# A change to a kernel

A Trainium2 kernel in raw Bass. Each change is traced through the code before it is run; then its result is given, and at the end why.

## The inputs

From the reference program:

~~~python
kernel_name = 'mk_xattn_ffn_d1_seqx_r4_7fadb3'
~~~

The reference program's inputs, by name, type and shape:

~~~text
x: float32 [4, 512, 512]
ctx_2048: float32 [4, 512, 512]
itok_BxS_0_1023: int32 [4, 512]
L0_xattn_W_kvc: float32 [512, 128]
L0_xattn_W_dq: float32 [512, 192]
L0_xattn_W_uq: float32 [192, 2048]
L0_xattn_W_qr: float32 [192, 1024]
L0_xattn_W_uk: float32 [128, 2048]
L0_xattn_W_kr: float32 [128, 64]
L0_xattn_W_uv: float32 [128, 2048]
L0_xattn_W_o: float32 [2048, 512]
L0_ffn_gate_w: float32 [2048, 512]
L0_ffn_gate_b: float32 [2048]
L0_ffn_val_w: float32 [2048, 512]
L0_ffn_val_b: float32 [2048]
L0_ffn_out_w: float32 [512, 2048]
L0_ffn_out_b: float32 [512]
~~~

## The kernel

This version passes the check below. Parts that the changes do not touch are left out, as marked.

~~~python
from contextlib import ExitStack
import numpy as np
import concourse.bass as bass
from concourse import mybir
ALU = mybir.AluOpType
ACT = mybir.ActivationFunctionType
AX = mybir.AxisListType
F32 = mybir.dt.float32
BF16 = mybir.dt.bfloat16
F16 = mybir.dt.float16
I32 = mybir.dt.int32
U32 = mybir.dt.uint32
P = 128
BATCH, LQ, LK, DM = 4, 512, 512, 512
H, HD, ROPE, KVC, QC = 16, 128, 64, 128, 192
HID = 2048
LOOKBACK = 8
NARROW = 96
NEG = -1e30
EPS = 1e-5
SCALE = float(1.0 / np.sqrt(HD + ROPE).astype(np.float32))
MAGIC = 12582912.0
TOK = BATCH * LQ
T = TOK // P
KD = DM // P
NG = 4
GH = H // NG
FC = 4
FK = HID // P
# ... lines 30 to 37 left out
def build(nc, x, ctxT, itok, itokT, cs, cosn, sinn, wkvc, wdq, uqT, ukT, uvT, wo, qr, kr, gate, val, outw,
          gate_b, val_b, out_b, y):
    WMAX = LK // P
    ctx = ExitStack()
    with ctx:
        def sb(name, shape, dt=F32):
            return ctx.enter_context(nc.sbuf_tensor(name, shape, dt))
        def sem(name):
            return ctx.enter_context(nc.semaphore(name))
        bank = [ctx.enter_context(nc.psum_tensor(f"bank{n}", [P, 512], F32)) for n in range(8)]
        ps_s = bank[0:2]
        ps_pt, ps_ol = bank[2:4]
        ps_qa, ps_qb = bank[4:6]
        ps_out, ps_prep = bank[6:8]
        kv_bank = (ps_s[0], ps_qa)
        uqk_banks = ((ps_qa, ps_qb), (ps_s[0], ps_s[1]))
        vo_banks = (ps_s[0], ps_s[1], ps_pt, ps_out)
        ps_g, ps_v, ps_tr = bank[0:2], bank[2:4], bank[4:6]
        ps_o, ps_xt = bank[6:8]
        x_all = sb("x_all", [P, T, DM])
        kv_cT = sb("kv_cT", [P, TOK])
        kropeT = sb("kropeT", [P, TOK])
        identf = sb("identf", [P, P])
        identb = sb("identb", [P, P], BF16)
        identh = sb("identh", [P, P], F16)
# ... lines 63 to 68 stand in the diff
        gpos_i = early[:, 0:16].bitcast(I32)
        lpos_i = early[:, 16:32].bitcast(I32)
        bpos_i = early[:, 32:48].bitcast(I32)
        bpos = early[:, 48:64]
        key_c = early[:, 64:80]
        rank = early[:, 80:96]
        val_c = early[:, 96:112].bitcast(F16).rearrange("p (t n) -> p t n", n=2)
        bad = early[:, 128:192].rearrange("p (n t) -> p n t", n=4)
        seg_s = sb("seg_s", [P, T])
        idx = sb("idx", [P, T], I32)
        idx_b = sb("idx_b", [P, T], I32)
        idx_cs = sb("idx_cs", [P, 1], I32)
        idx_y = sb("idx_y", [P, 1], I32)
        base = sb("base", [P, T])
        off_i = sb("off_i", [P, T], I32)
        flag = sb("flag", [P, 1])
        flag_i = sb("flag_i", [P, 1], I32)
        seg_hi = {1: sb("seg_hi1", [P, T]), WMAX: seg_s}
        seg_lo = {1: sb("seg_lo1", [P, T]), WMAX: sb("seg_lo4", [P, T])}
        asum = sb("asum", [P, NM, WCH])
        asum1 = sb("asum1", [P, NM])
        gam = sb("gam", [P, NM])
        xf = x_all[:, :, :].rearrange("p t n -> p (t n)")
        seg_r = xf[:, 0:2048].bitcast(I32)
# ... lines 93 to 136 left out
        csT = sb("csT", [P, 2, P])
        cs_sb = sb("cs_sb", [P, 2 * P])
        win = sb("win", [P, 4 * LK])
        qr_in = win[:, LK:4 * LK]
# ... lines 141 to 149 left out
        def key_windows(W):
            KB, HU = NARROW if W == 1 else P, GH // W
            KW, at = W * KB, W * P
            kwin = win[:, 0:KW]
            krz = win[:, at:at + 2 * KW].rearrange("p (n k) -> p n k", n=2)
            kvwin = win[0:KB, 3 * at:4 * at].bitcast(F16).rearrange("p (s w n) -> p s w n", s=2, w=W)
            wide = win[:, 2 * LK:4 * LK].rearrange("p (r j n) -> p r j n", r=2, j=GH)
            ol = [(wide[:, n, :, :].rearrange("p j n -> p (j n)") if W == 1 else ol_few[:, n, :])
                  .bitcast(F16).rearrange("p (s j n) -> p s j n", s=2, j=GH // W) for n in range(2)]
            return KB, KW, kwin, krz, kvwin, ol
        mask4 = sb("mask", [P, LK], BF16)
# ... lines 161 to 167 left out
        ql = [sb(f"ql{n}", [P, GH, P]) for n in range(2)]
        wkvc_sb = ql[0]
        kr_sb = ql[1]
        qrt = [sb(f"qrt{n}", [P, GH // 2, P]) for n in range(2)]
# ... lines 172 to 184 left out
        maskt4 = sb("maskt", [P, LK], BF16)
# ... lines 186 to 189 left out
        names = """const_ld seg_ld ctx_ld0 ctx_ld1 ctx_ld2 ctx_ld3 kvw_ld uw_ld vow_ld x0_ld x_ld qw_ld cs_ld st_ld bias_ld stored
            pool_const zeros sort_step onehot_ready perm_ps idx_ready seg_ready edge_ps
            flag_ready cs_idx y_idx kv_ps kv_ev kr_ps kr_mul kr_ready uqk_ps uqk_ev vo_ps vo_ev
            sc_done pt_done pv_done ql_done qr_done op_done xt_done qc_done kt_done
            max_done sub_done sum_done rec_done ol_ready rope_ab out_added win_copied mask_parts
# ... lines 195 to 200 left out
            squared squared_too sum_step tot_ps scale_step qr_hi qr_parts uqk_hi vo_hi qc_hi ol_hi
            s_ready h_ready mh_part mh_done gh_done rh_done sh_done hr_done
            hq_ready tr_done hqT_ready o_done so_ready xb_ready y_ready""".split()
        S = {n: sem(n) for n in names}
        block = ctx.enter_context(nc.Block())
        @block.sync
        def _(sp):
# ... lines 208 to 210 left out
            sp.dma_start(pr_all[:, 1, :], sinn).then_inc(S["const_ld"], 16)
            sp.dma_start(wkvc_sb[:, :, :], wkvc.rearrange("(k p) n -> p k n", p=P)).then_inc(S["kvw_ld"], 16)
            sp.dma_start(kr_sb[:, 0:2, :], kr).then_inc(S["kvw_ld"], 16)
# ... lines 214 to 227 left out
            def pieces(c):
                for m, w in enumerate((gate, val, outw)):
                    sp.dma_start(stage[:, m, :], w[bass.ds(c, 1)].rearrange("o p n -> (o p) n")).then_inc(S["st_ld"], 16)
# ... lines 231 to 251 left out
        def _(pe):
            def latent_keys(b):
                pe.wait_ge(S[f"ctx_ld{b}"], 16)
                wait(pe, S["kv_ev"], b - 1)
                for k in range(KD):
                    mm = nc.tensor.matmul(kv_bank[b % 2][:, :], wkvc_sb[:, k, :], ctx_sb[:, b, k, :],
                                          start=(k == 0), stop=(k == KD - 1))
                mm.then_inc(S["kv_ps"], 1)
            pe.wait_ge(S["kvw_ld"], 32)
            latent_keys(0)
            for b in range(BATCH):
# ... lines 263 to 265 left out
                for r in range(4):
                    for q in range(4):
                        mm = nc.tensor.matmul(ps_ol[:, 2 * (4 * b + r):2 * (4 * b + r) + 2], onehot[:, b % 2, q, r * P:(r + 1) * P],
                                              val_c[:, 4 * b + q, :], start=(q == 0), stop=(q == 3))
                mm.then_inc(S["perm_ps"], 1)
                pe.wait_ge(S["kv_ev"], b + 1)
                wait(pe, S["kr_mul"], 2 * b)
                nc.tensor.matmul(ps_s[1][:, :], kr_sb[:, 0, :], kv_cT[:, b * LK:(b + 1) * LK], start=True, stop=True)
                nc.tensor.matmul(ps_pt[:, :], kr_sb[:, 1, :], kv_cT[:, b * LK:(b + 1) * LK],
                                 start=True, stop=True).then_inc(S["kr_ps"], 1)
            def query_product(g):
                wait(pe, S["uqk_ev"], 2 * (g - 1))
                a, b = uqk_banks[g % 2]
                half = 64 * (g // 2)
                for j in range(GH):
# ... lines 281 to 283 left out
                    mm = nc.tensor.matmul(b[half:half + 64, j * P:(j + 1) * P], uqT_sb[:, h, P:QC], ukT_sb[:, h, :],
                                          start=True, stop=True)
                mm.then_inc(S["uqk_ps"], 1)
            def turn_x(i):
                wait(pe, S["kv_ready"], i)
                pe.wait_ge(S["xn_ready"], i + 1)
                for k in range(KD):
                    mm = nc.tensor.transpose(ps_prep[:, k * P:(k + 1) * P], xn[:, k * P:(k + 1) * P], identf[:, :])
                mm.then_inc(S["xt_done"], 1)
# ... lines 293 to 306 left out
            pe.wait_ge(S["zeros"], 1)
            pe.wait_ge(S["uw_ld"], 32)
            query_product(0)
            totals(0, slice(1, 5))
# ... lines 311 to 313 left out
            for n in range(2):
                mm = nc.tensor.matmul(ps_ol[:, 32 + n * T:32 + (n + 1) * T], sel[:, n, :], seg_s[:, :], start=True, stop=True)
            mm.then_inc(S["edge_ps"], 1)
# ... lines 317 to 323 left out
            totals(1, slice(0, 1))
# ... lines 325 to 332 left out
            def phase1(W):
                NU, HU = NG * W, GH // W
                KB, KW, kwin, krz, kvwin, ol = key_windows(W)
                mask = mask4[:, 0:KW]
                scores_read = S["exp_done" if W == 1 else "sub_done"]
                def turn_keys(i):
                    pe.wait_ge(S["qc_ready"], i + 1)
                    for w in range(W):
                        mm = nc.tensor.transpose(ps_prep[0:KB, w * P:(w + 1) * P], kwin[:, w * KB:(w + 1) * KB], identf[:, :])
                    mm.then_inc(S["kt_done"], 1)
                def project(i, g):
# ... lines 344 to 346 left out
                    for j in range(GH):
                        h = g * GH + j
                        o = ps_qa[:, j * P:(j + 1) * P]
                        for w, q in ((0, 0), (0, 1), (1, 0)):
                            nc.tensor.matmul(o, uqk1[:, w, h, :], qcs[:, 0, q, :], start=(w + q == 0), stop=False)
                        nc.tensor.matmul(o, uqk2h[:, h, :], qcs[:, 1, 1, :], start=False, stop=False)
                        mm = nc.tensor.matmul(o, uqk2l[:, h % 8, :], qcs[:, 1 + h // 8, 0, :], start=False, stop=True)
                    mm.then_inc(S["ql_done"], 1)
                    wait(pe, S["rope_ab"], G)
                    for j in range(GH // 2):
                        c = g * GH // 2 + j
                        o = ps_qb[:, j * P:(j + 1) * P]
                        for w, q in ((0, 0), (0, 1), (1, 0)):
                            nc.tensor.matmul(o, qr1[:, w, c, :], qcs[:, 0, q, :], start=(w + q == 0), stop=False)
                        nc.tensor.matmul(o, qr2h[:, c, :], qcs[:, 1, 1, :], start=False, stop=False)
                        mm = nc.tensor.matmul(o, qr2l[:, c % 4, :], qcs[:, 1 + c // 4, 0, :], start=False, stop=True)
                    mm.then_inc(S["qr_done"], 1)
                def scores(i, u):
                    U, g, s = i * NU + u, u // W, u % W
                    G = i * NG + g
                    wait(pe, scores_read, U - 1)
                    if s == 0:
                        pe.wait_ge(S["ql_ready"], G + 1)
                        pe.wait_ge(S["qr_ready"], G + 1)
                    if u == 0:
                        pe.wait_ge(S["win_ready"], i + 1)
# ... lines 373 to 383 stand in the diff
                    wait(pe, S["pt_ready"], U)
                    for k in range(8):
                        mm = nc.tensor.transpose(ps_pt[0:KB, :].bitcast(F16)[:, k * P:(k + 1) * P],
                                                 psplit[:, k // 4, k % 4 * KB:(k % 4 + 1) * KB], identh[:, :])
                    mm.then_inc(S["pt_done"], 1)
                def mix(U, i):
                    pe.wait_ge(S["pt_ready"], U + 1)
                    pe.wait_ge(S["kv_ready"], i + 1)
                    wait(pe, S["ol_ready"], U)
                    probs = ptT[0:KB, :].rearrange("p (s j w n) -> p s j w n", s=2, j=HU, w=W)
                    for w in range(W):
                        for k, q in ((0, 0), (0, 1), (1, 0)):
                            mm = nc.tensor.matmul(ps_ol[:, 0:HU * P], kvwin[:, k, w, :], probs[:, q, :, w, :],
                                                  start=(w + k + q == 0), stop=(w == W - 1 and k == 1))
                    mm.then_inc(S["pv_done"], 1)
                def out_proj(U, i, u):
                    pe.wait_ge(S["ol_ready"], U + 1)
                    if u == 0:
                        wait(pe, S["out_added"], i)
                    for j in range(HU):
                        h = u * HU + j
                        for w, q in ((0, 0), (0, 1), (1, 0)):
                            mm = nc.tensor.matmul(ps_out[:, :], ol[u % 2][:, q, j, :], vo[:, h, w, :],
                                                  start=(h + w + q == 0), stop=(h == H - 1 and w == 1))
                    mm.then_inc(S["op_done"], 1)
# ... lines 409 to 430 left out
                pe.wait_ge(S["qr_parts"], 1)
# ... lines 432 to 472 left out
            def turn_h(t, pieces):
                for j in pieces:
                    pe.wait_ge(S["hq_ready"], 2 * t + 1 + j // 2)
                    wait(pe, S["hqT_ready"], 4 * t + max(j - 1, 0))
                    for k in range(4):
                        mm = nc.tensor.transpose(ps_tr[j % 2][:, 0:256].bitcast(BF16)[:, k * P:(k + 1) * P],
                                                 hq[:, (4 * j + k) * P:(4 * j + k + 1) * P], identb[:, :])
                    mm.then_inc(S["tr_done"], 1)
            def down(t, pieces):
                wait(pe, S["y_ready"], t)
                for k in pieces:
                    if k % 4 == 0:
                        pe.wait_ge(S["hqT_ready"], 4 * t + k // 4 + 1)
                    mm = nc.tensor.matmul(ps_o[:, :], hqT[:, k, :], tern_o[:, k, :], start=(k == 0), stop=(k == FK - 1))
                if k == FK - 1:
                    mm.then_inc(S["o_done"], 1)
# ... lines 489 to 519 left out
        def _(act):
# ... lines 521 to 524 left out
            def q_out(i):
# ... lines 526 to 529 left out
                for rows, n in ((slice(0, P), 0), (slice(0, 64), 1), (slice(64, P), 2)):
# ... lines 531 to 533 left out
                nc.scalar.activation(csT[:, :, :], ps_prep[:, 2 * P:4 * P].rearrange("p (k n) -> p k n", k=2),
                                     ACT.Identity, scale=undo[:, 2:3]).then_inc(S["qc_hi"], 1)
            count = [0]
            def square(src, side, n, columns=None):
                for c in columns or range(0, src.shape[1], 1024):
                    w = min(1024, src.shape[1] - c)
# ... lines 540 to 543 left out
            def keys_copy(b):
                act.wait_ge(S["kv_ps"], b + 1)
                nc.scalar.copy(kv_cT[:, b * LK:(b + 1) * LK], kv_bank[b % 2][:, :]).then_inc(S["kv_ev"], 1)
            keys_copy(0)
            keys_copy(1)
            act.wait_ge(S["zeros"], 1)
# ... lines 550 to 560 left out
            for g in range(NG):
                act.wait_ge(S["uqk_ps"], g + 1)
                half = 64 * (g // 2)
# ... lines 564 to 566 left out
                for to in (0, 64):
                    ins = nc.scalar.activation(uqk2h[to:to + 64, g * GH:(g + 1) * GH, :],
                                               b[half:half + 64, :].rearrange("p (h n) -> p h n", h=GH),
                                               ACT.Identity, scale=up[half:half + 64, 1:2])
# ... lines 571 to 594 left out
            def phase1(W):
                NU, HU = NG * W, GH // W
                KB, KW, _, _, kvwin, ol = key_windows(W)
                nm, sm = ([r[:, 0:HU] for r in rs] for rs in (nm4, sm4))
# ... lines 599 to 603 left out
                def ql_out(i, g):
# ... lines 605 to 607 left out
                    nc.scalar.activation(ql[g % 2][:, :, :], ps_qa[:, :].rearrange("p (h n) -> p h n", h=GH),
# ... lines 609 to 613 left out
                def ol_high(U, r):
                    act.wait_ge(S["pv_done"], U + 1)
                    wait(act, S["op_done"], U - 1)
                    nc.scalar.copy(ol[r][:, 0, :, :], ps_ol[:, 0:HU * P].rearrange("p (j n) -> p j n", j=HU)).then_inc(S["ol_hi"], 1)
                def p_high(U, r):
                    act.wait_ge(S["p_ready"], U + 1)
                    wait(act, S["pt_done"], U)
                    nc.scalar.copy(psplit[:, 0, 0:HU * KW], pr[r][:, 0:HU * KW]).then_inc(S["p_hi"], 1)
# ... lines 622 to 626 left out
                def sign_w(i, m):
                    c = i - WCH
                    act.wait_ge(S["w_round"], c * NM + m + 1)
                    nc.scalar.activation(tern[:, m, bass.ds(c * WC, WC)], stage[:, m, :], ACT.Sign,
                                         bias=magic[:, 1:2]).then_inc(S["tern_done"], 1)
                def tile(i, first=False, last=False, sums=False, terns=False):
                    for u in range(NU):
# ... lines 634 to 636 left out
                        if W == 1:
                            act.wait_ge(S["nm_done"], U + 1)
                            wait(act, S["p_split"], U - 1)
                            for j in range(HU):
                                ins = nc.scalar.activation(pr[u % 2][:, j * KW:(j + 1) * KW], ps_s[u % 2][:, j * KW:(j + 1) * KW], ACT.Exp,
# ... lines 642 to 655 left out
                        if u % W == 0 and g < NM and sums:
                            if g == 0:
                                act.wait_ge(S["st_ld"], (i + 1) * 16 * NM)
                            nc.scalar.activation(stage[:, g, :], stage[:, g, :], ACT.Abs,
                                                 accum_out=asum[:, g, bass.ds(i, 1)]).then_inc(S["sums_done"], 1)
# ... lines 661 to 725 left out
            with act.Else():
                phase1(WMAX)
            xqT_out(0)
            ffn(0, first=True)
            ffn(1)
            with act.Fori(2, T - 1) as t:
                ffn(t)
            ffn(T - 1, last=True)
            hT_out(T - 1, range(4))
        @block.gpsimd
        def _(pool):
            nc.gpsimd.memset(identf[:, :], 0.0).then_inc(S["pool_const"], 1)
            nc.gpsimd.memset(sel[:, :, :], 0.0).then_inc(S["pool_const"], 1)
            nc.gpsimd.iota(gpos_i, pattern=[[P, T]], base=0, channel_multiplier=1)
            nc.gpsimd.iota(lpos_i, pattern=[[0, BATCH], [P, 4]], base=0, channel_multiplier=1)
            nc.gpsimd.iota(bpos_i, pattern=[[LQ, BATCH], [0, 4]], base=0, channel_multiplier=0)
            nc.gpsimd.iota(lrow_i, pattern=[[1, LQ]], base=0, channel_multiplier=0)
            nc.gpsimd.iota(iota_i, pattern=[[1, LK]], base=0, channel_multiplier=0).then_inc(S["pool_const"], 1)
            pool.wait_ge(S["pool_const"], 3)
            nc.gpsimd.affine_select(out=identf[:, :], in_=identf[:, :], compare_op=ALU.not_equal, fill=1.0, base=0,
                                    pattern=[[-1, P]], channel_multiplier=1).then_inc(S["pool_const"], 1)
            for n in range(2):
                nc.gpsimd.affine_select(out=sel[:, n, :], in_=sel[:, n, :], compare_op=ALU.not_equal, fill=1.0,
                                        base=-n * (P - 1), pattern=[[0, P]], channel_multiplier=1).then_inc(S["pool_const"], 1)
            nc.gpsimd.memset(ones[:, :], 1.0)
            nc.gpsimd.memset(mhalf[:, :], -0.5)
            nc.gpsimd.memset(magic[:, 0:1], MAGIC)
            nc.gpsimd.memset(magic[:, 1:2], -MAGIC)
            nc.gpsimd.memset(ssq[:, :, :, :], 0.0).then_inc(S["pool_const"], 1)
            pool.wait_ge(S["pool_const"], 7)
# ... lines 756 to 762 stand in the diff
                    .then_inc(S["x_ld" if t else "x0_ld"], 16)
            def gather_cs(i):
                wait(pool, S["qc_done"], i)
                nc.gpsimd.tensor_copy(idx_cs[:, :], idx_b[:, bass.ds(i, 1)]).then_inc(S["cs_idx"], 1)
                pool.wait_ge(S["cs_idx"], i + 1)
                nc.gpsimd.tensor_tensor(carry_p[:, :], mhalf[:, :], mhalf[:, :], ALU.add)
                nc.gpsimd.indirect_dma_start(cs_sb[:, :], None, cs, bass.IndirectOffsetOnAxis(ap=idx_cs[:, :].bitcast(U32), axis=0)) \
                    .then_inc(S["cs_ld"], 16)
            def inv_std(i, veps, done):
                pool.wait_ge(veps, i + 1)
                nc.gpsimd.tensor_tensor(rstd[:, :], ve[:, :], mhalf[:, :], ALU.pow).then_inc(done, 1)
            pool.wait_ge(S["idx_ready"], 1)
            gather_x(0)
            gather_cs(0)
            for t in range(1, T):
                gather_x(t)
                if t == T // 2:
                    inv_std(0, S["veps_done"], S["rstd_ready"])
            def phase1(W):
# ... lines 782 to 790 stand in the diff
                    wait(pool, S["sc_done"], (G - 1) * W)
                    nc.gpsimd.tensor_tensor(qrt[g % 2][:, :, :], tA[:, :, :], tB[:, :, :], ALU.add).then_inc(S["qr_ready"], 1)
                def tile(i, last=False):
                    for u in range(NU):
                        U, g = i * NU + u, u // W
                        if W == 1 and g < NG - 1:
                            rope_add(i, g + 1)
                        elif W == 1 and not last:
                            rope_add(i + 1, 0)
                        if last and u == NU - 1:
                            pool.wait_ge(S["ql_done"], T * NG)
                            pool.wait_ge(S["qr_done"], T * NG)
                            pool.wait_ge(S["tern_done"], NM * WCH)
                            nc.gpsimd.memset(projw[:, 0:2048], 0.0)
                            nc.gpsimd.memset(stf[:, 576:640], 0.0).then_inc(S["brow_zero"], 1)
                        pool.wait_ge(S["rec_done"], U + 1)
                        p3 = pr[u % 2][:, 0:HU * KW].rearrange("p (j n) -> p j n", j=HU)
                        nc.gpsimd.tensor_tensor(p3, p3, rc[u % 2][:, :].unsqueeze(2).to_broadcast([P, HU, KW]),
                                                ALU.mult).then_inc(S["p_ready"], 1)
                        if u % W == 0 and W > 1:
                            if g < NG - 1:
                                rope_add(i, g + 1)
                            elif not last:
                                rope_add(i + 1, 0)
# ... lines 815 to 824 left out
            def x_bias(t):
                xt = x_all[:, bass.ds(t, 1), :].rearrange("p o n -> p (o n)")
                nc.gpsimd.tensor_tensor(xt, xt, ob_sb, ALU.add).then_inc(S["xb_ready"], 1)
            def scatter_y(t):
                pool.wait_ge(S["y_ready"], t + 1)
                wait(pool, S["stored"], t * 16)
                nc.gpsimd.tensor_copy(idx_y[:, :], idx[:, bass.ds(t, 1)]).then_inc(S["y_idx"], 1)
                pool.wait_ge(S["y_idx"], t + 1)
                nc.gpsimd.tensor_tensor(carry_p[:, :], mhalf[:, :], mhalf[:, :], ALU.add)
                nc.gpsimd.indirect_dma_start(y, bass.IndirectOffsetOnAxis(ap=idx_y[:, :].bitcast(U32), axis=0),
                                             y_sb, None).then_inc(S["stored"], 16)
            def ffn(t, first=False, last=False):
                if not last:
                    inv_std(t + 1, S["veps2"], S["rstd2"])
                pool.wait_ge(S["xn2"], t + 1)
                x_bias(t)
                if not first:
                    scatter_y(t - 1)
            pool.wait_ge(S["flag_ready"], 1)
            spread = pool.value_load(flag_i[0:1, 0:1], min_val=0, max_val=4 * T)
            with pool.If(spread < 1):
                phase1(1)
            with pool.Else():
                phase1(WMAX)
            pool.wait_ge(S["bias_ld"], 16)
            ffn(0, first=True)
            ffn(1)
            with pool.Fori(2, T - 1) as t:
                ffn(t)
            ffn(T - 1, last=True)
            scatter_y(T - 1)
# ... lines 856 to 861 stand in the diff
            nc.vector.tensor_copy(identh[:, :], identf[:, :])
            nc.vector.tensor_copy(bpos[:, :], bpos_i[:, :])
            nc.vector.tensor_copy(val_c[:, :, 0], gpos_i[:, :])
            dve.wait_ge(S["seg_ld"], 32)
            step = [0]
            def stepped(ins):
                ins.then_inc(S["sort_step"], 1)
                step[0] += 1
                dve.wait_ge(S["sort_step"], step[0])
            stepped(nc.vector.tensor_scalar(val_c[:, :, 1], seg_i[:, :], -1.0, float(LK + LOOKBACK), ALU.max, ALU.min))
            stepped(nc.vector.scalar_tensor_tensor(out=key_c[:, :], in0=val_c[:, :, 1], scalar=float(LQ), in1=lpos_i[:, :],
                                                   op0=ALU.mult, op1=ALU.add))
            stepped(nc.vector.tensor_scalar(key_r, seg_r, -1.0, float(LK + LOOKBACK), ALU.max, ALU.min))
            stepped(nc.vector.scalar_tensor_tensor(out=key_r.rearrange("p (b n) -> p b n", b=BATCH),
                                                   in0=key_r.rearrange("p (b n) -> p b n", b=BATCH), scalar=float(LQ),
                                                   in1=lrow_i.unsqueeze(1).to_broadcast([P, BATCH, LQ]),
                                                   op0=ALU.mult, op1=ALU.add))
            dve.wait_ge(S["const_ld"], 32)
            def sort_batch(b):
                for q in range(4):
                    t = 4 * b + q
                    stepped(nc.vector.tensor_scalar(sort_junk, key_r[:, b * LQ:(b + 1) * LQ], key_c[:, t:t + 1], None,
                                                    ALU.is_lt, ALU.add, accum_out=rank[:, t:t + 1]))
                wait(dve, S["perm_ps"], b - 1)
# ... lines 886 to 889 left out
            for b in range(BATCH):
                if b < BATCH - 1:
                    sort_batch(b + 1)
                kb = slice(b * LK, (b + 1) * LK)
                dve.wait_ge(S["kr_ps"], b + 1)
                nc.vector.tensor_tensor(kropeT[:, kb], ps_s[1][:, :], cosn_sb, ALU.mult).then_inc(S["kr_mul"], 1)
                wait(dve, S["kr_ready"], b)
                nc.vector.tensor_tensor(pt_sb[:, :], ps_pt[:, :], sinn_sb, ALU.mult).then_inc(S["kr_mul"], 1)
                dve.wait_ge(S["kr_mul"], 2 * b + 2)
                nc.vector.tensor_tensor(kropeT[:, kb], kropeT[:, kb], pt_sb[:, :], ALU.add).then_inc(S["kr_ready"], 1)
# ... lines 900 to 910 left out
            def scales(n, columns):
# ... lines 912 to 915 left out
                stepped_s(nc.vector.tensor_tensor(bound[:, 0, a], bound[:, 0, a], bound[:, 1, a], ALU.mult))
                stepped_s(nc.vector.tensor_scalar(bound[:, 0, a], bound[:, 0, a], 1e-30, None, ALU.max))
                stepped_s(nc.vector.tensor_scalar(bexp[:, a], bound[:, 0, a].bitcast(I32), 24, None, ALU.logical_shift_right))
                stepped_s(nc.vector.tensor_scalar(up[:, a].bitcast(I32), bexp[:, a], -float(1 << 23), 204.0 * (1 << 23), ALU.mult, ALU.add))
                stepped_s(nc.vector.tensor_scalar(inv[:, a].bitcast(I32), bexp[:, a], float(1 << 23), 50.0 * (1 << 23), ALU.mult, ALU.add))
            dve.wait_ge(S["squared"], 3 + 2 + 2 + 1 + 2)
            scales(0, slice(1, 5))
            stepped_s(nc.vector.tensor_tensor(undo[:, 1:3], inv[:, 1:3], inv[:, 3:4].to_broadcast([P, 2]), ALU.mult))
# ... lines 924 to 926 left out
            stepped(nc.vector.tensor_scalar(base[:, :], base[:, :], float(LK - NARROW), None, ALU.min))
            nc.vector.tensor_scalar(bad[:, 0, :], least, 0.0, None, ALU.is_lt)
            nc.vector.tensor_scalar(bad[:, 1, :], most, float(LK + LOOKBACK - 1), None, ALU.is_gt)
            stepped(nc.vector.tensor_scalar(bad[:, 3, :], most, float(LK - 1), None, ALU.min))
# ... lines 931 to 939 left out
            def low(dst, src, n, high, rows=slice(0, P)):
                return nc.vector.scalar_tensor_tensor(out=dst, in0=src, scalar=up[rows, n:n + 1], in1=high,
                                                      op0=ALU.mult, op1=ALU.subtract)
            def stats(i, bn, aggr, veps):
                nc.vector.bn_stats(st6[:, :], x_all[:, bass.ds(i, 1), :].rearrange("p o n -> p (o n)")).then_inc(bn, 1)
# ... lines 945 to 949 left out
            def norm(i, rs, done):
                dve.wait_ge(rs, i + 1)
                nc.vector.tensor_scalar(xn[:, :], x_all[:, bass.ds(i, 1), :].rearrange("p o n -> p (o n)"),
                                        mv[:, 0:1], rstd[:, :], ALU.subtract, ALU.mult).then_inc(done, 1)
            def q_low(i):
                dve.wait_ge(S["qc_hi"], i + 1)
                low(qcs[:, 0, 1, :], ps_prep[:, 0:P], 3, qcs[:, 0, 0, :])
                ins = low(qcs[64:P, 1, 1, :], ps_prep[64:P, P:2 * P], 3, qcs[64:P, 2, 0, :], slice(64, P))
                ins.then_inc(S["qc_ready"], 1)
            def square_half(n):
                dve.wait_ge(S["vow_ld"], 32)
                nc.vector.scalar_tensor_tensor(out=ptT, in0=ternf[:, n * 1024:(n + 1) * 1024], scalar=1.0,
                                               in1=ternf[:, n * 1024:(n + 1) * 1024], op0=ALU.mult, op1=ALU.mult,
                                               accum_out=ssq[:, 1, 0, n:n + 1]).then_inc(S["squared_too"], 1)
                dve.wait_ge(S["squared_too"], n - 3)
            for g in range(NG):
                dve.wait_ge(S["uqk_hi"], g + 1)
                rows, hs = slice(64 * (g // 2), 64 * (g // 2) + 64), slice((g % 2) * GH, (g % 2 + 1) * GH)
# ... lines 968 to 982 left out
            dve.wait_ge(S["squared"], 10 + 2 + 4)
            scales(1, slice(0, 1))
            stepped_s(nc.vector.tensor_tensor(undo[:, 0:1], inv[:, 0:1], inv[:, 4:5], ALU.mult))
            dve.wait_ge(S["qr_hi"], 1)
            low(qr1[:, 1, :, :], qr_in[:, 0:1024].rearrange("p (h n) -> p h n", n=P), 2, qr1[:, 0, :, :])
            for at in (0, 64):
                rows, c = slice(at, at + 64), at // 16
                ins = low(qr2l[rows, :, :], qr_in[rows, 1024:1536].rearrange("p (h n) -> p h n", n=P), 2, qr2h[rows, c:c + 4, :], rows)
            ins.then_inc(S["qr_parts"], 1)
            def output_products_low(heads):
                for h in heads:
                    dve.wait_ge(S["vo_hi"], h + 1)
                    low(vo[:, h, 1, :], vo_banks[h % 4][:, :], 0, vo[:, h, 0, :]).then_inc(S["vo_ev"], 1)
            def phase1(W):
                NU, HU = NG * W, GH // W
                KB, KW, kwin, krz, kvwin, ol = key_windows(W)
                mask, maskt = mask4[:, 0:KW], maskt4[:, 0:KW]
                mx, sm, rc, nm = ([r[:, 0:HU] for r in rs] for rs in (mx4, sm4, rc4, nm4))
                def first_key(i):
                    if W == 1:
                        return dve.value_load(off_i[0:1, bass.ds(i, 1)], min_val=0, max_val=TOK - NARROW)
                    return (i // 4) * LK
                def windows(i, off):
# ... lines 1006 to 1013 stand in the diff
                    dve.wait_ge(S["win_copied"], 3 * i + 3)
                    nc.vector.tensor_tensor(mask[:, :], mask[:, :], maskt[:, :], ALU.add).then_inc(S["win_ready"], 1)
                def rope_mul(i, g):
                    G = i * NG + g
                    n = GH // 2
                    dve.wait_ge(S["qr_done"], G + 1)
                    dve.wait_ge(S["qc_ready"], i + 1)
# ... lines 1021 to 1030 stand in the diff
                    nc.vector.tensor_tensor(ol[r][:, 1, :, :], ps_ol[:, 0:HU * P].rearrange("p (j n) -> p j n", j=HU),
                                            ol[r][:, 0, :, :], ALU.subtract).then_inc(S["ol_ready"], 1)
                def keys_low(i):
                    dve.wait_ge(S["kv_hi"], i + 1)
                    low(kvwin[:, 1, :, :], ps_prep[0:KB, 0:W * P].rearrange("p (w n) -> p w n", w=W), 4,
                        kvwin[:, 0, :, :], slice(0, KB)).then_inc(S["kv_ready"], 1)
                def p_low(U, r):
                    dve.wait_ge(S["p_hi"], U + 1)
                    nc.vector.tensor_tensor(psplit[:, 1, 0:HU * KW], pr[r][:, 0:HU * KW], psplit[:, 0, 0:HU * KW], ALU.subtract).then_inc(S["p_split"], 1)
                def add_out(i):
                    dve.wait_ge(S["op_done"], (i + 1) * NU)
                    xt = x_all[:, bass.ds(i, 1), :].rearrange("p o n -> p (o n)")
                    nc.vector.scalar_tensor_tensor(out=xt, in0=ps_out[:, :], scalar=undo[:, 0:1], in1=xt,
                                                   op0=ALU.mult, op1=ALU.add).then_inc(S["out_added"], 1)
                def tile(i, first=False, last=False):
                    for u in range(NU):
                        U, g = i * NU + u, u // W
                        sc3 = ps_s[u % 2][:, 0:HU * KW].rearrange("p (j n) -> p j n", j=HU)
                        p3 = pr[u % 2][:, 0:HU * KW].rearrange("p (j n) -> p j n", j=HU)
                        ends = u == NU - 1 and not last
                        off = first_key(i + 1) if ends else None
                        dve.wait_ge(S["sc_done"], U + 1)
                        nc.vector.tensor_reduce(mx[u % 2][:, :], sc3, AX.X, ALU.max).then_inc(S["max_done"], 1)
                        dve.wait_ge(S["max_done"], U + 1)
                        if W == 1:
                            nc.vector.tensor_scalar(nm[u % 2][:, :], mx[u % 2][:, :], -SCALE, None, ALU.mult).then_inc(S["nm_done"], 1)
                        else:
                            nc.vector.tensor_tensor(p3, sc3, mx[u % 2][:, :].unsqueeze(2).to_broadcast([P, HU, KW]),
                                                    ALU.subtract).then_inc(S["sub_done"], 1)
                        if ends:
                            windows(i + 1, off)
# ... lines 1062 to 1070 left out
                            dve.wait_ge(S["sum_done"], U + 1)
                        nc.vector.reciprocal(rc[u % 2][:, :], sm[u % 2][:, :]).then_inc(S["rec_done"], 1)
                        if u % W == 0 and W > 1:
                            if g < NG - 1:
                                rope_mul(i, g + 1)
                            elif not last:
                                rope_mul(i + 1, 0)
                        if u == 0 and first:
                            dve.wait_ge(S["x_ld"], 16 * (T - 1))
                        if u == 0 and not last:
                            wait(dve, S["xt_done"], i + 1)
                            stats(i + 1, S["bn_done"], S["aggr_done"], S["veps_done"])
                        p_low(U, u % 2)
                        if not (first and u == 0):
                            latent_out(U - 1, (u - 1) % 2)
                        if u == 0:
                            keys_low(i)
                        if u == 1 and not first:
                            add_out(i - 1)
                        if u % W == 0 and g == 2 and not last:
                            q_low(i + 1)
                        if last and u == NU - 1:
                            dve.wait_ge(S["qr_ready"], T * NG)
                            quant_x(0)
# ... lines 1095 to 1102 stand in the diff
                with dve.Fori(1, WCH) as i:
                    tile(i)
                dve.wait_ge(S["sums_done"], NM * WCH)
                nc.vector.tensor_reduce(asum1[:, :], asum[:, :, :], AX.X, ALU.add).then_inc(S["asum_red"], 1)
                dve.wait_ge(S["gam_ps"], 1)
                nc.vector.tensor_scalar(gam[:, :], ps_prep[:, 0:NM], 1.0 / (DM * HID), 1e-5, ALU.mult, ALU.max).then_inc(S["gam_a"], 1)
                dve.wait_ge(S["gam_a"], 1)
                stepb = [0]
                def stepped_b(ins):
                    ins.then_inc(S["bias_step"], 1)
                    stepb[0] += 1
                    dve.wait_ge(S["bias_step"], stepb[0])
                dve.wait_ge(S["b_ld"], 32)
                stepped_b(nc.vector.reciprocal(rgam[:, :], gam[:, :]))
                for m in range(2):
                    stepped_b(nc.vector.tensor_scalar(b_sb[:, m, :], b_sb[:, m, :], rgam[:, m:m + 1], None, ALU.mult))
                stepped_b(nc.vector.tensor_copy(bsplit[:, 0, :, :], b_sb[:, :, :]))
                stepped_b(nc.vector.tensor_tensor(brest[:, :, :], b_sb[:, :, :], bsplit[:, 0, :, :], ALU.subtract))
                stepped_b(nc.vector.tensor_copy(bsplit[:, 1, :, :], brest[:, :, :]))
                stepped_b(nc.vector.tensor_tensor(b_sb[:, :, :], brest[:, :, :], bsplit[:, 1, :, :], ALU.subtract))
                stepped_b(nc.vector.tensor_copy(bsplit[:, 2, :, :], b_sb[:, :, :]))
                with dve.Fori(WCH, T - 1) as i:
                    tile(i)
                tile(T - 1, last=True)
                latent_out(T * NU - 1, (NU - 1) % 2)
                add_out(T - 1)
            def quant_x(t):
# ... lines 1130 to 1137 left out
                nc.vector.tensor_scalar(dx[:, :], gxc[:, :], 1.0 / 127.0, None, ALU.mult).then_inc(S["dx2"], 1)
                dve.wait_ge(S["rx2"], t + 1)
                nc.vector.tensor_scalar(sx[:, :], rx[:, :], 127.0, None, ALU.mult).then_inc(S["sx2"], 1)
                dve.wait_ge(S["sx2"], t + 1)
                nc.vector.tensor_scalar(xn[:, :], xn[:, :], sx[:, :], MAGIC, ALU.mult, ALU.add).then_inc(S["xr2"], 1)
# ... lines 1143 to 1145 left out
                nc.vector.tensor_copy(sxs[:, 0:3], sx.to_broadcast([P, 3])).then_inc(S["sx_high"], 1)
# ... lines 1147 to 1149 left out
                nc.vector.tensor_copy(sxs[:, 3:5], sxr.to_broadcast([P, 2])).then_inc(S["sx_mid"], 1)
                dve.wait_ge(S["sx_mid"], 2 * t + 2)
                nc.vector.tensor_tensor(sxs[:, 5:6], sxr, sxs[:, 3:4], ALU.subtract).then_inc(S["sx_parts"], 1)
            def scale_x(t):
                dve.wait_ge(S["dx2"], t + 1)
                nc.vector.tensor_scalar(sgv[:, :], gam[:, 0:2], dx[:, :], None, ALU.mult).then_inc(S["sgv_ready"], 1)
# ... lines 1156 to 1160 left out
            def chunk(t, c):
# ... lines 1162 to 1165 left out
                nc.vector.scalar_tensor_tensor(out=h_sb[:, c * 512:(c + 1) * 512], in0=ps_v[c % 2][:, :], scalar=sgv[:, 1:2],
                                               in1=s_sb[c % 2], op0=ALU.mult, op1=ALU.mult).then_inc(S["h_ready"], 1)
                if c:
                    max_h(t, c - 1)
            def quant_h(t):
# ... lines 1171 to 1177 left out
                nc.vector.tensor_scalar(sh[:, :], rh[:, :], 127.0, None, ALU.mult).then_inc(S["sh_done"], 1)
                dve.wait_ge(S["sh_done"], t + 1)
                for n in range(2):
                    half = h_sb[:, n * 1024:(n + 1) * 1024]
                    nc.vector.tensor_scalar(half, half, sh[:, :], MAGIC, ALU.mult, ALU.add).then_inc(S["hr_done"], 1)
            def finish(t):
# ... lines 1184 to 1186 left out
                xt = x_all[:, bass.ds(t, 1), :].rearrange("p o n -> p (o n)")
                wait(dve, S["stored"], t * 16)
                nc.vector.scalar_tensor_tensor(out=y_sb, in0=ps_o[:, :], scalar=so[:, :], in1=xt,
                                               op0=ALU.mult, op1=ALU.add).then_inc(S["y_ready"], 1)
            def scale_o(t):
                wait(dve, S["y_ready"], t)
                nc.vector.tensor_scalar(so[:, :], gh[:, :], 1.0 / 127.0, gam[:, 2:3], ALU.mult, ALU.mult).then_inc(S["so_ready"], 1)
# ... lines 1194 to 1204 left out
                if not first:
                    finish(t - 1)
                scale_o(t)
            dve.wait_ge(S["flag_ready"], 1)
            spread = dve.value_load(flag_i[0:1, 0:1], min_val=0, max_val=4 * T)
            with dve.If(spread < 1):
                phase1(1)
            with dve.Else():
                phase1(WMAX)
            scale_x(0)
            ffn(0, first=True)
            ffn(1)
            with dve.Fori(2, T - 1) as t:
                ffn(t)
            ffn(T - 1, last=True)
            finish(T - 1)
def kernel(x, ctx_2048, itok_BxS_0_1023, L0_xattn_W_kvc, L0_xattn_W_dq, L0_xattn_W_uq, L0_xattn_W_qr,
           L0_xattn_W_uk, L0_xattn_W_kr, L0_xattn_W_uv, L0_xattn_W_o, L0_ffn_gate_w, L0_ffn_gate_b,
           L0_ffn_val_w, L0_ffn_val_b, L0_ffn_out_w, L0_ffn_out_b):
    import concourse.bacc as bacc
    from concourse.bass_utils import run_bass_kernel_spmd
    a = np.asarray
    half = ROPE // 2
# ... lines 1228 to 1240 stand in the diff
        "itok": a(itok_BxS_0_1023).reshape(TOK),
        "itokT": a(itok_BxS_0_1023).reshape(T, P).T,
        "cs": cs, "cosn": cosn, "sinn": sinn,
        "wkvc": a(L0_xattn_W_kvc),
        "wdq": np.concatenate([dq, dq[:, P:QC]], axis=1),
        "uqT": a(L0_xattn_W_uq).T,
        "ukT": a(L0_xattn_W_uk).T,
# ... lines 1248 to 1254 stand in the diff
        "gate_b": a(L0_ffn_gate_b), "val_b": a(L0_ffn_val_b), "out_b": a(L0_ffn_out_b),
    }
    arrays = {n: np.ascontiguousarray(v) for n, v in arrays.items()}
    nc = bacc.Bacc("TRN2", target_bir_lowering=False, num_devices=1)
    args = [nc.dram_tensor(f"in_{n}", v.shape, mybir.dt.from_np(v.dtype), kind="ExternalInput").ap() for n, v in arrays.items()]
    args.append(nc.dram_tensor("y", (TOK, DM), F32, kind="ExternalOutput").ap())
    build(nc, *args)
    r = run_bass_kernel_spmd(nc, [{f"in_{n}": v for n, v in arrays.items()}], core_ids=[0])
    return r.results[0]["y"].reshape(BATCH, LQ, DM)
~~~

## The check

Each version is built for the chip and then run in the instruction-level simulator with its race detector on. The run must end, and the outputs must be finite and agree with the reference within bounds. A version can fail by a data race, a semaphore race, a deadlock, NaN or inf, wrong values, a read of memory that it has not written, or a refusal by the build. The simulator fills memory that was never written with NaN and refuses most reads of bytes that still belong to an earlier tile.

## Change 1, to the kernel above

~~~diff
--- before.py
+++ after.py
@@ -63,6 +63,7 @@
         ones = sb("ones", [P, P])
         iota = sb("iota", [P, LK], F16)
         mhalf = sb("mhalf", [P, 1])
+        rows_of = sb("rows_of", [P, 2])
         seg_i = sb("seg_i", [P, T], I32)
         xnT = sb("xnT", [P, KD, P])
         early = xnT[:, :, :].rearrange("p k n -> p (k n)")
@@ -373,11 +374,13 @@
                     bk = ps_s[u % 2]
                     nc.tensor.matmul(bk[:, 0:HU * KW], identb[:, :], mask[:, :].unsqueeze(1).to_broadcast([P, HU, KW]),
                                      start=True, stop=False)
+                    pair = min(2, HU)
                     for j in range(HU):
                         hh = s * HU + j
-                        o = bk[:, j * KW:(j + 1) * KW]
-                        nc.tensor.matmul(o, ql[g % 2][:, hh, :], kwin[:, :], start=False, stop=False)
-                        mm = nc.tensor.matmul(o, qrt[g % 2][:, hh // 2, :], krz[:, hh % 2, :], start=False, stop=(j == HU - 1))
+                        nc.tensor.matmul(bk[:, j * KW:(j + 1) * KW], ql[g % 2][:, hh, :], kwin[:, :], start=False, stop=False)
+                        if j % pair == pair - 1:
+                            mm = nc.tensor.matmul(bk[:, (j + 1 - pair) * KW:(j + 1) * KW], qrt[g % 2][:, hh // 2, :],
+                                                  krz[:, hh % 2 + 1 - pair:hh % 2 + 1, :], start=False, stop=(j == HU - 1))
                     mm.then_inc(S["sc_done"], 1)
                 def turn_probs(U):
                     pe.wait_ge(S["p_split"], U + 1)
@@ -756,7 +759,6 @@
             nc.gpsimd.memset(ssq[:, 1, 2:5, 0:1], 1.0 / P).then_inc(S["pool_const"], 1)
             pool.wait_ge(S["pool_const"], 8)
             nc.gpsimd.memset(ssq[:, 1, 3, 0:1], float(DM) / P)
-            nc.gpsimd.memset(win[:, 0:LK], 0.0)
             nc.gpsimd.memset(qcs[:, :, :, :], 0.0).then_inc(S["zeros"], 1)
             def gather_x(t):
                 nc.gpsimd.indirect_dma_start(x_all[:, t, :], None, x, bass.IndirectOffsetOnAxis(ap=idx[:, t:t + 1].bitcast(U32), axis=0)) \
@@ -782,9 +784,6 @@
                 NU, HU = NG * W, GH // W
                 KW = key_windows(W)[1]
                 rc = [r[:, 0:HU] for r in rc4]
-                if W > 1:
-                    pool.wait_ge(S["qr_parts"], 1)
-                    nc.gpsimd.memset(key_windows(W)[3], 0.0).then_inc(S["zeros"], 1)
                 def rope_add(i, g):
                     G = i * NG + g
                     pool.wait_ge(S["rope_ab"], G + 1)
@@ -856,6 +855,9 @@
             pool.wait_ge(S["stored"], 16 * T)
         @block.vector
         def _(dve):
+            for n in range(4):
+                nc.vector.memset(rows_of[32 * n:32 * n + 32, n % 2:n % 2 + 1], 1.0)
+                nc.vector.memset(rows_of[32 * n:32 * n + 32, 1 - n % 2:2 - n % 2], 0.0)
             dve.wait_ge(S["pool_const"], 4)
             nc.vector.tensor_copy(iota[:, :], iota_i)
             nc.vector.tensor_copy(identb[:, :], identf[:, :])
@@ -1006,8 +1008,9 @@
                     wait(dve, S["sc_done"], i * NU)
                     wait(dve, S["kt_done"], i)
                     nc.vector.tensor_copy(kwin[:, :], kv_cT[:, bass.ds(off, KW)]).then_inc(S["win_copied"], 1)
-                    nc.vector.tensor_copy(krz[0:64, 0, :], kropeT[0:64, bass.ds(off, KW)]).then_inc(S["win_copied"], 1)
-                    nc.vector.tensor_copy(krz[64:P, 1, :], kropeT[64:P, bass.ds(off, KW)]).then_inc(S["win_copied"], 1)
+                    for n in range(2):
+                        nc.vector.tensor_scalar(krz[:, n, :], kropeT[:, bass.ds(off, KW)], rows_of[:, n:n + 1], None,
+                                                ALU.mult).then_inc(S["win_copied"], 1)
                     nc.vector.tensor_scalar(mask[:, :], iota[:, 0:KW], seg_hi[W][:, bass.ds(i, 1)], NEG, ALU.is_gt, ALU.mult).then_inc(S["mask_parts"], 1)
                     nc.vector.tensor_scalar(maskt[:, :], iota[:, 0:KW], seg_lo[W][:, bass.ds(i, 1)], NEG, ALU.is_lt, ALU.mult).then_inc(S["mask_parts"], 1)
                     dve.wait_ge(S["mask_parts"], 2 * i + 2)
@@ -1021,10 +1024,9 @@
                     wait(dve, S["qr_ready"], G)
                     nc.vector.tensor_tensor(tA[:, :, :], ps_qb[:, 0:n * P].rearrange("p (j n) -> p j n", j=n),
                                             csT[:, 0, :].unsqueeze(1).to_broadcast([P, n, P]), ALU.mult)
-                    for q in range(4):
-                        here, there = slice(32 * q, 32 * q + 32), slice(32 * (q ^ 1), 32 * (q ^ 1) + 32)
+                    for here, there in ((slice(0, 64), slice(64, P)), (slice(64, P), slice(0, 64))):
                         ins = nc.vector.tensor_tensor(tB[here, :, :], ps_qb[there, 0:n * P].rearrange("p (j n) -> p j n", j=n),
-                                                      csT[there, 1, :].unsqueeze(1).to_broadcast([32, n, P]), ALU.mult)
+                                                      csT[there, 1, :].unsqueeze(1).to_broadcast([64, n, P]), ALU.mult)
                     ins.then_inc(S["rope_ab"], 1)
                 def latent_out(U, r):
                     dve.wait_ge(S["ol_hi"], U + 1)
@@ -1095,8 +1097,6 @@
                 output_products_low(range(0, H // 2))
                 rope_mul(0, 0)
                 dve.wait_ge(S["zeros"], 1)
-                if W > 1:
-                    dve.wait_ge(S["zeros"], 2)
                 windows(0, first_key(0))
                 output_products_low(range(H // 2, H))
                 tile(0, first=True)
@@ -1228,13 +1228,16 @@
     inv = (np.float32(1.0) / np.float32(10000.0) ** (np.arange(half, dtype=np.float32) / np.float32(half))).astype(np.float32)
     ang = np.arange(LQ, dtype=np.float32)[:, None] * inv
     cos, sin = np.cos(ang).astype(np.float32), np.sin(ang).astype(np.float32)
-    cs = np.concatenate([cos] * 4 + [sin, -sin] * 2, axis=1)
+    cs = np.concatenate([cos] * 4 + [sin, sin, -sin, -sin], axis=1)
     cosn = np.concatenate([cos.T] * 4, axis=0)
-    sinn = np.concatenate([-sin.T, sin.T] * 2, axis=0)
+    sinn = np.concatenate([-sin.T, -sin.T, sin.T, sin.T], axis=0)
+    def halves(w):
+        return np.concatenate([w[:, 0:half], w[:, 0:half], w[:, half:ROPE], w[:, half:ROPE]], axis=1)
     def swap(w):
-        return np.concatenate([w.reshape(w.shape[0], -1, 2, half)[:, :, 1:2], w.reshape(w.shape[0], -1, 2, half)[:, :, 0:1]],
-                              axis=2).reshape(w.shape)
-    dq, wqr, wkr = a(L0_xattn_W_dq), a(L0_xattn_W_qr), a(L0_xattn_W_kr)
+        return np.concatenate([w[:, half:ROPE], w[:, 0:half]], axis=1)
+    def pairs(w):
+        return w.reshape(w.shape[0], -1, 2, 2, half).transpose(0, 1, 3, 2, 4).reshape(w.shape)
+    dq, wqr, wkr = a(L0_xattn_W_dq), pairs(a(L0_xattn_W_qr)), a(L0_xattn_W_kr)
     arrays = {
         "x": a(x).reshape(TOK, DM),
         "ctxT": a(ctx_2048).transpose(0, 2, 1),
@@ -1248,7 +1251,7 @@
         "uvT": a(L0_xattn_W_uv).T,
         "wo": a(L0_xattn_W_o),
         "qr": np.concatenate([wqr[0:P], np.concatenate([wqr[P:QC, 0:512], wqr[P:QC, 512:1024]], axis=0)], axis=1),
-        "kr": np.stack([np.concatenate([wkr, wkr], axis=1), np.concatenate([swap(wkr), swap(wkr)], axis=1)], axis=1),
+        "kr": np.stack([halves(wkr), halves(swap(wkr))], axis=1),
         "gate": a(L0_ffn_gate_w).T.reshape(KD, P, 2, HID // 2).transpose(0, 2, 1, 3).reshape(WCH, P, WC),
         "val": a(L0_ffn_val_w).T.reshape(KD, P, 2, HID // 2).transpose(0, 2, 1, 3).reshape(WCH, P, WC),
         "outw": a(L0_ffn_out_w).T.reshape(WCH, 2, P, DM).transpose(0, 2, 1, 3).reshape(WCH, P, WC),
~~~

### Trace

1. Hunks in order.
- Adds SBUF `rows_of` [128,2] fp32.
- `scores`: the rope matmul now runs once per `pair` of heads, on PSUM `bk`, `qrt`, `krz`.
- Pool setup: the memset of `win[:, 0:LK]` goes.
- Pool `phase1`: for W>1, the `qr_parts` wait and the `krz` memset with its second `zeros` increment go.
- DVE start: eight memsets into `rows_of`.
- `windows`: two half-partition copies become two full-height `tensor_scalar` multiplies.
- `rope_mul`: four 32-row products become two 64-row ones.
- DVE `phase1`: the wait for `zeros` 2 goes.
- Host: `cs`, `sinn`, `halves`, `swap`, `pairs`, `wqr` and `kr` are relaid.

2. `rows_of` values. For n=0, rows 0:32 get column 0 = 1 and column 1 = 0. For n=1, rows 32:64 get column 1 = 1 and column 0 = 0. n=2 repeats n=0 and n=3 repeats n=1. Every byte of both columns is written. Start partitions 0, 32, 64 and 96 with 32 rows are ordinary DVE operands. `rows_of` itself holds eight bytes a partition, and the total cannot be formed from the printed lines.

3. Is `rows_of` settled before it is used as a pointer scalar? The Trainium skill's VectorE page says that back-to-back DVE instructions do not make such a read safe. Here the memsets open the queue and the first reader is `windows(0, ...)`. Between them stand many `stepped` calls, each with `dve.wait_ge(S["sort_step"], step[0])` on a later DVE instruction. A FIFO engine whose later instruction has completed has finished the memsets, so this closes.

4. Pairing with W=1: HU=4, KW=96, pair=2.
- j=0: ql product into columns 0:96.
- j=1: ql product into 96:192, then the rope product into `bk[:, 0:192]` with `krz[:, 0:2, :]` and `qrt[.., hh//2]` = chunk 0.
- j=2: ql product into 192:288.
- j=3: ql product into 288:384, then the rope product into 192:384 with chunk 1 and stop=True.
The moving operand is [128,2,96] against a flat 192-column output, the same form as the mask matmul with [P,HU,KW] against HU*KW. The mask matmul has start=True over all 384 columns, so every later product adds. `mm` is bound by the last rope matmul, which carries `sc_done`.

5. Pairing with W=4: HU=1, KW=512, pair=1. `j % 1 == 0` holds, the output is 0:512, and the plane is `krz[:, hh%2:hh%2+1, :]`. For s=0..3 the planes are 0,1,0,1 and the chunks 0,0,1,1. One bank of 512 fp32 is filled exactly, and stop is true at j=0.

6. Does removing the zero fills leave unwritten bytes in `krz`? For W=1, `krz` is win columns 128:320. Both planes n=0,1 are now written over all 128 rows and 96 columns from `kropeT`. `kwin` (0:96) is copied whole, and `kvwin` (384:512, rows 0:96) is written by ACT and DVE. The gaps 96:128 and 320:384 fall in no printed operand. For W=4, `krz` is 512:1536, also fully written. Multiplying by zero would keep a NaN, so `kropeT` must be complete: each batch's 512 columns are produced on 128 rows by the `cosn_sb` and `pt_sb` steps, for all four batches, before phase1.

7. For W=4 `krz` lies over `qr_in` (512:2048), and the Pool fill used to wait for `qr_parts`. Who still reads `qr_in` when DVE writes? The `low(...)` calls for `qr1` and `qr2l` are on DVE itself; the last one increments `qr_parts`, PE waits for that before `project(0, 0)`, and DVE waits for that product's `qr_done` in `rope_mul(0, 0)` before `windows(0, ...)` writes. ACT's high parts are signalled by `qr_hi`, and DVE does `dve.wait_ge(S["qr_hi"], 1)` before those reads. The squares on ACT are covered by the wait for `squared` 16. The exact ACT lines are omitted, but the old Pool fill depended on the same chain through `qr_parts`, which DVE increments after it. No reader is left open.

8. The `zeros` semaphore. Printed waits are for 1 on PE, ACT and DVE, and the only wait for 2 is removed along with its increment. The increment to 1 remains on the `qcs` memset. Nothing printed starves. Pool's lost `qr_parts` wait: its next work, `rope_add`, waits for `rope_ab`, and DVE reaches `rope_mul(0, 0)` after `qr_parts`.

9. `win_copied` counts: one copy plus two multiplies is 3 per window. The first wait is 3 at i=0, a middle one 24 at i=7, the last 48 at i=15. `win_ready` follows on DVE and PE waits for it before the scores. For overwrites, `wait(dve, S["sc_done"], i * NU)` covers every PE read of the previous `krz`, now including the paired one. The register offset `bass.ds(off, KW)` is on the stream input as before, and a [P,1] fp32 scalar with mult is a legal form.

10. Key layout. `halves(wkr)` gives row blocks first, first, second, second. `swap` then `halves` gives second, second, first, first, and `sinn` is -sin, -sin, sin, sin. Block 0 holds k1·cos − k2·sin, and block 2 holds k2·cos + k1·sin. Plane 0 keeps blocks 0 and 2, and plane 1 keeps blocks 1 and 3, so each plane holds one full rotated key.

11. Query layout. `pairs` reshapes 1024 columns into (8, head 2, half 2, 32) and swaps head with half. Each 128-column chunk is then even-first, odd-first, even-second, odd-second. The even head sits in blocks 0 and 2, matching plane 0, and the odd head matches plane 1. Splitting at columns 512 moves whole chunks, so the `c` and `c + 4` indexing still names the same pairs. Shapes stay [192,1024], and `kr` stays [128,2,128].

12. Query rotation. `cs` columns 128:256 are sin, sin, -sin, -sin, which become rows of `csT[:, 1, :]`. For here=0:64, there=64:128 the factor is -sin on the second halves: q1·cos − q2·sin. For here=64:128, there=0:64 it is sin on the first halves: q2·cos + q1·sin. Signs agree with the keys. Does the wider shift break a partition rule? Starts are 0 and 64 with 64 rows; both inputs begin at `there`, and only one is in SBUF, so the two-SBUF-input hang clause does not apply. Together the two products write all rows of `tB`, and the later one carries `rope_ab` on a FIFO engine.

13. Weighing. No race, starvation, unwritten read or sign mismatch was found. The riskiest new access is the W=4 multiply into `krz` over `qr_in`, closed by `dve.wait_ge(S["qr_hi"], 1)` for ACT and, for DVE's own reads, by its wait for `qr_done` in `rope_mul(0, 0)`, which PE raises only after `qr_parts`. What remains uncertain is the omitted lines and the SBUF total. The forecast is that this version passes.

Verdict before the run: it passes the check (chance of passing: 90 in 100).

### Result

The version passed the check. It also gave the right result on a Trainium2 chip.

## Why change 1 passed

A near version failed with a data race:

~~~text
RaceCondition: Serialization hazard (Pool instruction with Q7 core 2 writing SBUF partitions 32-47 then Pool instruction with Q7 core 0 writing SBUF partitions 32-47): the earlier instruction is Pool instruction #17 and engine Pool is only synchronized with Pool instructions through #12 when the current instruction issues; two Q7 cores both reading, or both writing, the same 16 SBUF partitions at the same time can corrupt data and hang the Pool engine (seen on trn2 hardware). Make the Pool engine wait for the earlier instruction's completion before it issues the current one.
Earlier instruction:
[cut]
~~~

From that version to this one:

~~~diff
--- before.py
+++ after.py
@@ -753,7 +753,4 @@
             nc.gpsimd.memset(ones[:, :], 1.0)
             nc.gpsimd.memset(mhalf[:, :], -0.5)
-            for n in range(4):
-                nc.gpsimd.memset(rows_of[32 * n:32 * n + 32, n % 2:n % 2 + 1], 1.0)
-                nc.gpsimd.memset(rows_of[32 * n:32 * n + 32, 1 - n % 2:2 - n % 2], 0.0)
             nc.gpsimd.memset(magic[:, 0:1], MAGIC)
             nc.gpsimd.memset(magic[:, 1:2], -MAGIC)
@@ -859,4 +856,7 @@
         @block.vector
         def _(dve):
+            for n in range(4):
+                nc.vector.memset(rows_of[32 * n:32 * n + 32, n % 2:n % 2 + 1], 1.0)
+                nc.vector.memset(rows_of[32 * n:32 * n + 32, 1 - n % 2:2 - n % 2], 0.0)
             dve.wait_ge(S["pool_const"], 4)
             nc.vector.tensor_copy(iota[:, :], iota_i)
~~~

The place that could most easily break is the filling of `rows_of` in 32-row blocks. Here it stays on the Vector engine: `nc.vector.memset(rows_of[32 * n:32 * n + 32, n % 2:n % 2 + 1], 1.0)`. The engine is not split into Q7 cores, so the blocks raise no such hazard.

The near version issued the same eight memsets on Pool, after `nc.gpsimd.memset(ones[:, :], 1.0)` and the `mhalf` memset, with no wait between. By the message, Q7 cores are counted from the operand's start partition. A full-height write has core 2 on partitions 32-47. The block starting at partition 32 puts core 0 there. Pool was synchronized only through #12 and the earlier write was #17. The pair is likely a full-height memset such as `mhalf` and the n=1 block of `rows_of`; the message names no lines. The deciding rule comes from the message: two cores may not both write the same 16 partitions at once without a completion wait.

The Vector memsets also reach their first reader safely. `stepped` makes the engine wait on later instructions, in a strict FIFO queue, before `windows` reads `rows_of` as a pointer scalar. The new layout and `krz` coverage agree with the code, and the chip run gave the right result.

The trace in hindsight. Steps 2 and 3 treat the lines that the near version places elsewhere: every byte of `rows_of` is written, by DVE, and settled before use. They did not ask why those eight memsets stand on DVE and not on Pool, which is the fault that the near run exposes. Steps 4 to 12 close the accumulation, coverage, counts and rotation; recounted, `win_copied` is 3, 24 and 48 at i=0, 7 and 15, and `squared` is 16. Step 7 rested on left-out ACT lines and step 2 left the SBUF total open; the result settles the second for this version.

To carry over. When small partition-block fills are added beside full-height Pool instructions, count the Q7 cores from each operand's start partition and look for a completion wait between them; check also which engine issues the fills.
